# First attention: respacing the score tiles, the max transposes and the output transposes across the tensor and vector engines

A Trainium2 kernel in raw Bass, reviewed for correctness before it was run.

## The reference

~~~python
import numpy as np
import jax
import jax.numpy as jnp
def _softmax(x, axis=-1):
    return jax.nn.softmax(x, axis=axis)
def _gelu(x):
    return jax.nn.gelu(x, approximate=True)
def _silu(x):
    return jax.nn.silu(x)
def _sigmoid(x):
    return jax.nn.sigmoid(x)
def _layernorm(x, axis=-1, eps=1e-05):
    m = jnp.mean(x, axis=axis, keepdims=True)
    v = jnp.var(x, axis=axis, keepdims=True)
    return (x - m) / jnp.sqrt(v + eps)
def _scatter_add(tgt, idx, src, axis=0):
    return tgt.at[idx].add(src)
def _segment_sum(src, seg, n):
    return jax.ops.segment_sum(src, seg, n)
kernel_name = 'mk_seq_preln_d1_jaxref_r4_7795d9'
def setup_inputs(seed: int=0):
    np.random.seed(seed)
    _w = jnp.asarray
    def _L0_attn_setup():
        import jax, jax.numpy as jnp
        import numpy as np
        EMB = 256
        H = 16
        D = EMB // H
        EPS = 1e-05
        SM_SCALE = 1.0
        CAUSAL = True
        NEG = -1e+30
        def _layernorm(t, g, b):
            m = jnp.mean(t, axis=-1, keepdims=True)
            v = jnp.mean(jnp.square(t - m), axis=-1, keepdims=True)
            return (t - m) * jax.lax.rsqrt(v + EPS) * g + b
        key = jax.random.key(seed)
        ks = jax.random.split(key, 8)
        N, L = (2, 512)
        x = jax.random.normal(ks[0], (N, L, EMB), dtype=jnp.float32)
        mask = jnp.ones((N, L), dtype=jnp.int32)
        s = 0.02
        Wq = jax.random.normal(ks[1], (EMB, EMB), dtype=jnp.float32) * s
        Wk = jax.random.normal(ks[2], (EMB, EMB), dtype=jnp.float32) * s
        Wv = jax.random.normal(ks[3], (EMB, EMB), dtype=jnp.float32) * s
        Wo = jax.random.normal(ks[4], (EMB, EMB), dtype=jnp.float32) * s
        bo = jnp.zeros((EMB,), dtype=jnp.float32)
        gq = jnp.ones((D,), dtype=jnp.float32)
        bq = jnp.zeros((D,), dtype=jnp.float32)
        gk = jnp.ones((D,), dtype=jnp.float32)
        bk = jnp.zeros((D,), dtype=jnp.float32)
        return {'x': x, 'mask': mask, 'Wq': Wq, 'Wk': Wk, 'Wv': Wv, 'gq': gq, 'bq': bq, 'gk': gk, 'bk': bk, 'Wo': Wo, 'bo': bo}
    _L0_attn_in = _L0_attn_setup()
    def _L0_ffn_setup():
        import jax, jax.numpy as jnp
        import numpy as np
        B, T, C = (2, 512, 256)
        H, D = (16, 64)
        CR = 8
        R = C // CR
        ROPE = D // 2
        NOPE = D - ROPE
        E, K, I, S = (8, 2, 128, 1)
        THETA = 100000.0
        EPS = 1e-05
        def _rmsnorm(x, w):
            rms = jnp.sqrt(jnp.mean(x * x, axis=-1, keepdims=True) + EPS)
            return w * (x / rms)
        def _rope(xh):
            d = xh.shape[-1]
            t = jnp.arange(xh.shape[2], dtype=jnp.float32)
            freqs = 1.0 / THETA ** (jnp.arange(0, d, 2, dtype=jnp.float32) / d)
            ang = jnp.outer(t, freqs)
            cos, sin = (jnp.cos(ang), jnp.sin(ang))
            xr = xh.reshape(xh.shape[:-1] + (d // 2, 2))
            x0, x1 = (xr[..., 0], xr[..., 1])
            rot = jnp.stack([x0 * cos - x1 * sin, x0 * sin + x1 * cos], axis=-1)
            return rot.reshape(xh.shape)
        def _attention(x, Wq, Wkva, Wkvb, Wo):
            b, t, _ = x.shape
            q = (x @ Wq).reshape(b, t, H, D).transpose(0, 2, 1, 3)
            ckv = x @ Wkva
            kv_latent, k_rope = (ckv[:, :, :R], ckv[:, :, R:])
            kv = (kv_latent @ Wkvb).reshape(b, t, H, NOPE).transpose(0, 2, 1, 3)
            k_rope = jnp.broadcast_to(k_rope[:, None, :, :], (b, H, t, ROPE))
            q_nope, q_rope = (q[..., :NOPE], q[..., NOPE:])
            q = jnp.concatenate([q_nope, _rope(q_rope)], axis=-1)
            k = jnp.concatenate([kv, _rope(k_rope)], axis=-1)
            v = jnp.concatenate([kv, jnp.zeros_like(k_rope)], axis=-1)
            att = jnp.einsum('bhqd,bhkd->bhqk', q, k) / jnp.sqrt(jnp.float32(D))
            mask = jnp.tril(jnp.ones((t, t), dtype=bool))
            att = jnp.where(mask, att, jnp.float32(-jnp.inf))
            att = jax.nn.softmax(att, axis=-1)
            y = jnp.einsum('bhqk,bhkd->bhqd', att, v)
            y = y.transpose(0, 2, 1, 3).reshape(b, t, H * D)
            return y @ Wo
        def _experts(x_flat, Wg, Wu, Wd):
            g = jax.nn.silu(jnp.einsum('nc,eci->nei', x_flat, Wg))
            u = jnp.einsum('nc,eci->nei', x_flat, Wu)
            return jnp.einsum('nei,eic->nec', g * u, Wd)
        def _moe(x, Wgate, expert_bias, Wg, Wu, Wd, sWg, sWu, sWd):
            b, t, c = x.shape
            xf = x.reshape(-1, c)
            shared = jnp.mean(_experts(xf, sWg, sWu, sWd), axis=1)
            logits = xf @ Wgate + expert_bias
            probs = jax.nn.softmax(logits, axis=-1)
            topk_p, topk_i = jax.lax.top_k(probs, K)
            topk_p = topk_p / jnp.sum(topk_p, axis=-1, keepdims=True)
            comb = jnp.sum(jax.nn.one_hot(topk_i, E, dtype=xf.dtype) * topk_p[..., None], axis=1)
            routed = jnp.einsum('ne,nec->nc', comb, _experts(xf, Wg, Wu, Wd))
            return (shared + routed).reshape(b, t, c)
        key = jax.random.key(seed)
        ks = jax.random.split(key, 16)
        w = lambda k, shp: jax.random.normal(k, shp, dtype=jnp.float32) * 0.02
        return {'x': jax.random.normal(ks[0], (B, T, C), dtype=jnp.float32), 'w_ln1': jnp.ones((C,), jnp.float32), 'Wq': w(ks[1], (C, H * D)), 'Wkva': w(ks[2], (C, R + ROPE)), 'Wkvb': w(ks[3], (R, H * NOPE)), 'Wo': w(ks[4], (H * D, C)), 'w_ln2': jnp.ones((C,), jnp.float32), 'Wgate': w(ks[5], (C, E)), 'expert_bias': jnp.zeros((E,), jnp.float32), 'Wg': w(ks[6], (E, C, I)), 'Wu': w(ks[7], (E, C, I)), 'Wd': w(ks[8], (E, I, C)), 'sWg': w(ks[9], (S, C, I)), 'sWu': w(ks[10], (S, C, I)), 'sWd': w(ks[11], (S, I, C))}
    _L0_ffn_in = _L0_ffn_setup()
    _d = {'L0_attn_x': _L0_attn_in['x'], 'L0_attn_mask': _L0_attn_in['mask'], 'L0_attn_Wq': _L0_attn_in['Wq'], 'L0_attn_Wk': _L0_attn_in['Wk'], 'L0_attn_Wv': _L0_attn_in['Wv'], 'L0_attn_gq': _L0_attn_in['gq'], 'L0_attn_bq': _L0_attn_in['bq'], 'L0_attn_gk': _L0_attn_in['gk'], 'L0_attn_bk': _L0_attn_in['bk'], 'L0_attn_Wo': _L0_attn_in['Wo'], 'L0_attn_bo': _L0_attn_in['bo'], 'L0_ffn_w_ln1': _L0_ffn_in['w_ln1'], 'L0_ffn_Wq': _L0_ffn_in['Wq'], 'L0_ffn_Wkva': _L0_ffn_in['Wkva'], 'L0_ffn_Wkvb': _L0_ffn_in['Wkvb'], 'L0_ffn_Wo': _L0_ffn_in['Wo'], 'L0_ffn_w_ln2': _L0_ffn_in['w_ln2'], 'L0_ffn_Wgate': _L0_ffn_in['Wgate'], 'L0_ffn_expert_bias': _L0_ffn_in['expert_bias'], 'L0_ffn_Wg': _L0_ffn_in['Wg'], 'L0_ffn_Wu': _L0_ffn_in['Wu'], 'L0_ffn_Wd': _L0_ffn_in['Wd'], 'L0_ffn_sWg': _L0_ffn_in['sWg'], 'L0_ffn_sWu': _L0_ffn_in['sWu'], 'L0_ffn_sWd': _L0_ffn_in['sWd']}
    _x0 = _d['L0_attn_x']
    _d['L0_attn_x'] = jax.random.normal(jax.random.fold_in(jax.random.key(seed), 1), (16, 512, 256), dtype=_x0.dtype)
    del _x0
    return _d
def reference(L0_attn_x, L0_attn_mask, L0_attn_Wq, L0_attn_Wk, L0_attn_Wv, L0_attn_gq, L0_attn_bq, L0_attn_gk, L0_attn_bk, L0_attn_Wo, L0_attn_bo, L0_ffn_w_ln1, L0_ffn_Wq, L0_ffn_Wkva, L0_ffn_Wkvb, L0_ffn_Wo, L0_ffn_w_ln2, L0_ffn_Wgate, L0_ffn_expert_bias, L0_ffn_Wg, L0_ffn_Wu, L0_ffn_Wd, L0_ffn_sWg, L0_ffn_sWu, L0_ffn_sWd):
    def _L0_attn_ref(x, mask, Wq, Wk, Wv, gq, bq, gk, bk, Wo, bo):
        import jax, jax.numpy as jnp
        import numpy as np
        EMB = 256
        H = 16
        D = EMB // H
        EPS = 1e-05
        SM_SCALE = 1.0
        CAUSAL = True
        NEG = -1e+30
        def _layernorm(t, g, b):
            m = jnp.mean(t, axis=-1, keepdims=True)
            v = jnp.mean(jnp.square(t - m), axis=-1, keepdims=True)
            return (t - m) * jax.lax.rsqrt(v + EPS) * g + b
        N, L, _ = x.shape
        q = (x @ Wq.T).reshape(N, L, H, D).transpose(0, 2, 1, 3)
        k = (x @ Wk.T).reshape(N, L, H, D).transpose(0, 2, 1, 3)
        v = (x @ Wv.T).reshape(N, L, H, D).transpose(0, 2, 1, 3)
        q = _layernorm(q, gq, bq)
        k = _layernorm(k, gk, bk)
        scores = jnp.einsum('nhld,nhmd->nhlm', q, k) * SM_SCALE
        if CAUSAL:
            causal = jnp.tril(jnp.ones((L, L), dtype=bool))
            scores = jnp.where(causal, scores, NEG)
        attn = jax.nn.softmax(scores, axis=-1)
        out = jnp.einsum('nhlm,nhmd->nhld', attn, v)
        out = out.transpose(0, 2, 1, 3).reshape(N, L, EMB)
        return out @ Wo.T + bo
    def _L0_ffn_ref(x, w_ln1, Wq, Wkva, Wkvb, Wo, w_ln2, Wgate, expert_bias, Wg, Wu, Wd, sWg, sWu, sWd):
        import jax, jax.numpy as jnp
        import numpy as np
        B, T, C = (2, 512, 256)
        H, D = (16, 64)
        CR = 8
        R = C // CR
        ROPE = D // 2
        NOPE = D - ROPE
        E, K, I, S = (8, 2, 128, 1)
        THETA = 100000.0
        EPS = 1e-05
        def _rmsnorm(x, w):
            rms = jnp.sqrt(jnp.mean(x * x, axis=-1, keepdims=True) + EPS)
            return w * (x / rms)
        def _rope(xh):
            d = xh.shape[-1]
            t = jnp.arange(xh.shape[2], dtype=jnp.float32)
            freqs = 1.0 / THETA ** (jnp.arange(0, d, 2, dtype=jnp.float32) / d)
            ang = jnp.outer(t, freqs)
            cos, sin = (jnp.cos(ang), jnp.sin(ang))
            xr = xh.reshape(xh.shape[:-1] + (d // 2, 2))
            x0, x1 = (xr[..., 0], xr[..., 1])
            rot = jnp.stack([x0 * cos - x1 * sin, x0 * sin + x1 * cos], axis=-1)
            return rot.reshape(xh.shape)
        def _attention(x, Wq, Wkva, Wkvb, Wo):
            b, t, _ = x.shape
            q = (x @ Wq).reshape(b, t, H, D).transpose(0, 2, 1, 3)
            ckv = x @ Wkva
            kv_latent, k_rope = (ckv[:, :, :R], ckv[:, :, R:])
            kv = (kv_latent @ Wkvb).reshape(b, t, H, NOPE).transpose(0, 2, 1, 3)
            k_rope = jnp.broadcast_to(k_rope[:, None, :, :], (b, H, t, ROPE))
            q_nope, q_rope = (q[..., :NOPE], q[..., NOPE:])
            q = jnp.concatenate([q_nope, _rope(q_rope)], axis=-1)
            k = jnp.concatenate([kv, _rope(k_rope)], axis=-1)
            v = jnp.concatenate([kv, jnp.zeros_like(k_rope)], axis=-1)
            att = jnp.einsum('bhqd,bhkd->bhqk', q, k) / jnp.sqrt(jnp.float32(D))
            mask = jnp.tril(jnp.ones((t, t), dtype=bool))
            att = jnp.where(mask, att, jnp.float32(-jnp.inf))
            att = jax.nn.softmax(att, axis=-1)
            y = jnp.einsum('bhqk,bhkd->bhqd', att, v)
            y = y.transpose(0, 2, 1, 3).reshape(b, t, H * D)
            return y @ Wo
        def _experts(x_flat, Wg, Wu, Wd):
            g = jax.nn.silu(jnp.einsum('nc,eci->nei', x_flat, Wg))
            u = jnp.einsum('nc,eci->nei', x_flat, Wu)
            return jnp.einsum('nei,eic->nec', g * u, Wd)
        def _moe(x, Wgate, expert_bias, Wg, Wu, Wd, sWg, sWu, sWd):
            b, t, c = x.shape
            xf = x.reshape(-1, c)
            shared = jnp.mean(_experts(xf, sWg, sWu, sWd), axis=1)
            logits = xf @ Wgate + expert_bias
            probs = jax.nn.softmax(logits, axis=-1)
            topk_p, topk_i = jax.lax.top_k(probs, K)
            topk_p = topk_p / jnp.sum(topk_p, axis=-1, keepdims=True)
            comb = jnp.sum(jax.nn.one_hot(topk_i, E, dtype=xf.dtype) * topk_p[..., None], axis=1)
            routed = jnp.einsum('ne,nec->nc', comb, _experts(xf, Wg, Wu, Wd))
            return (shared + routed).reshape(b, t, c)
        x = x + _attention(_rmsnorm(x, w_ln1), Wq, Wkva, Wkvb, Wo)
        residual = x
        xn = _rmsnorm(x, w_ln2)
        x_out = _moe(xn, Wgate, expert_bias, Wg, Wu, Wd, sWg, sWu, sWd)
        return residual + x_out
    x = L0_attn_x
    x = x + _L0_attn_ref(_layernorm(x, axis=-1), L0_attn_mask, L0_attn_Wq, L0_attn_Wk, L0_attn_Wv, L0_attn_gq, L0_attn_bq, L0_attn_gk, L0_attn_bk, L0_attn_Wo, L0_attn_bo)
    x = x + _L0_ffn_ref(_layernorm(x, axis=-1), L0_ffn_w_ln1, L0_ffn_Wq, L0_ffn_Wkva, L0_ffn_Wkvb, L0_ffn_Wo, L0_ffn_w_ln2, L0_ffn_Wgate, L0_ffn_expert_bias, L0_ffn_Wg, L0_ffn_Wu, L0_ffn_Wd, L0_ffn_sWg, L0_ffn_sWu, L0_ffn_sWd)
    return x
_drawn_inputs = setup_inputs
def setup_inputs(seed=0):
    import zlib
    import numpy as np
    out = dict(_drawn_inputs(seed))
    spreads = {'L0_attn_gq': (1.0, 0.6),
     'L0_attn_bq': (0.0, 0.8),
     'L0_attn_gk': (1.0, 0.6),
     'L0_attn_bk': (0.0, 0.8),
     'L0_attn_bo': (0.0, 0.1),
     'L0_ffn_w_ln1': (1.0, 0.6),
     'L0_ffn_w_ln2': (1.0, 0.6),
     'L0_ffn_expert_bias': (0.0, 0.8)}
    factors = {'L0_ffn_Wq': 8.0,
     'L0_ffn_Wkva': 8.0,
     'L0_ffn_Wkvb': 8.0,
     'L0_ffn_Wo': 8.0,
     'L0_ffn_Wgate': 8.0,
     'L0_ffn_Wg': 8.0,
     'L0_ffn_Wu': 8.0,
     'L0_ffn_Wd': 8.0,
     'L0_ffn_sWg': 8.0,
     'L0_ffn_sWu': 8.0,
     'L0_ffn_sWd': 8.0}
    for name, (base, spread) in spreads.items():
        noise = np.random.default_rng([zlib.crc32(name.encode()), seed]).standard_normal(out[name].shape)
        drawn = base * np.exp(spread * noise) if base else spread * noise
        out[name] = jnp.asarray(drawn.astype(out[name].dtype))
    for name, factor in factors.items():
        out[name] = (out[name] * factor).astype(out[name].dtype)
    return out
~~~

## The kernel before

This version passed the check below.

Parts that the change does not touch are left out, as marked.

~~~python
from contextlib import ExitStack
import numpy as np
import concourse.bass as bass
from concourse import mybir
F32 = mybir.dt.float32
F32R = mybir.dt.float32r
BF16 = mybir.dt.bfloat16
ALU = mybir.AluOpType
ACT = mybir.ActivationFunctionType
AX = mybir.AxisListType
P = 128
NB, L, C = 16, 512, 256
NT = L // P
KC = C // P
H = 16
D = C // H
HP = 32
G = 4
NG = H // G
M = 1
NM = G // M
SPLITS = 6
SLOTS = 8
SD = SPLITS * D
R = 32
DK = 2 * R
E, I = 8, 128
NE = E + 1
EPS = 1e-5
UNITS = NG * NT
FILLS = 11
CHUNKS = 10
S_RING, ST_RING, PAIRS = 3, 3, 3
FILL_AT = ((0, 1), (2, 3), (4, 5), (6, 7), (8,), (9,), (10,), (), (), ())
BLOCKS = NG * NT * (NT + 1) // 2
ACT_COPIES = tuple(n in (2, 5, 8) for n in range(NT * (NT + 1) // 2))
def acts(n):
    return ACT_COPIES[n % len(ACT_COPIES)]
def act_count(n):
    return sum(acts(i) for i in range(n))
ACT_BLOCKS = act_count(BLOCKS)
DVE_BLOCKS = BLOCKS - ACT_BLOCKS
ORDER = (0, 1, 2, 3)
def tile_of(u):
    return ORDER[u % NT]
def first_block(u):
    return u // NT * NT * (NT + 1) // 2 + sum(j + 1 for j in ORDER[:u % NT])
def fill(f):
    if f == 0:
        return 0, (0, 1, 2, 3)
    if f < 3:
        return 1, (2 * f - 2, 2 * f - 1)
    return (2, (f - 3,)) if f < 7 else (3, (f - 7,))
class Signal:
    def __init__(self, sem, per_batch, before=0):
        self.sem, self.per_batch, self.before = sem, per_batch, before
    def at(self, b, n):
        return b * self.per_batch + (self.before + n)
def build(nc, t):
    ctx = ExitStack()
    with ctx:
        _build(nc, ctx, t)
def _build(nc, ctx, dram):
    base = (nc.sbuf_base + 63) // 64 * 64
    place = [base]
    def at(name, shape, dt, offset):
        return nc.alloc_sbuf_tensor_at(name, shape, dt, offset=offset)
    def size(shape, dt):
        n = 2 if dt == BF16 else 4
        for s in shape[1:]:
            n *= s
        return (n + 63) // 64 * 64
    def new(name, shape, dt):
        x = at(name, shape, dt, place[0])
        place[0] += size(shape, dt)
        return x
    wqkv = new("wqkv", [P, 2, KC, 3 * C], F32R)
    woa = new("woa", [P, 2, KC, C], F32R)
    wq2 = new("wq2", [P, 2, KC, H * DK], F32R)
    wkv = new("wkv", [P, 2, KC, 3 * R], F32R)
    wob = new("wob", [P, 2, NG, C], F32R)
    wgu = new("wgu", [P, 2, NE, KC, 2 * I], F32R)
    wd = new("wd", [P, 2, NE, C], F32R)
    wgate = new("wgate", [P, 2, KC, E], F32R)
    ident = new("ident", [P, P], F32)
    ident16 = new("ident16", [P, P], BF16)
    mask16 = new("mask16", [P, P], BF16)
    maskt16 = new("maskt16", [P, P], BF16)
    cosq = new("cosq", [P, NT, R], F32)
    sinq = new("sinq", [P, NT, R], F32)
    coskt = new("coskt", [P, L], F32)
    gam = new("gam", [P, 2, D], F32)
    bet = new("bet", [P, 2, D], F32)
    bo = new("bo", [P, C], F32)
    ebias = new("ebias", [P, E], F32)
    below = new("below", [P, E, E], F32)
    expo = new("expo", [P, NT], F32)
    stats = new("stats", [P, 3, NT, 6], F32)
    mv = new("mv", [P, 3, NT, 2], F32)
    var = new("var", [P, 3, 2, NT], F32)
    rstd = new("rstd", [P, 3, 2, NT], F32)
    squares = new("squares", [P, NT], F32)
    ssq = new("ssq", [P, 2, 2 * H], F32)
    lnv = new("lnv", [P, 2, 2 * H], F32)
    rq = new("rq", [P, 2, 4, 2 * H], F32)
    negmax = new("negmax", [P, UNITS, G], F32)
    nm1 = new("nm1", [P, NG, G, NT], F32)
    nms = new("nms", [P, 2, 2, G * NT], BF16)
    nmt = new("nmt", [2 * G * NT, 2, P], BF16)
    sums = new("sums", [P, UNITS, G], F32)
    rsum = new("rsum", [P, UNITS, G], F32)
    lg = new("lg", [P, NT, E], F32)
    lmax = new("lmax", [P, NT], F32)
    lsh = new("lsh", [P, NT, E], F32)
    pexp = new("pexp", [P, NT, E], F32)
    cmp1 = new("cmp1", [P, NT, E, E], F32)
    cmp2 = new("cmp2", [P, NT, E, E], F32)
    rank = new("rank", [P, NT, E], F32)
    chosen = new("chosen", [P, NT, E], F32)
    den = new("den", [P, NT], F32)
    rden = new("rden", [P, NT], F32)
    comb = new("comb", [P, NT, E], F32)
    arena = place[0]
    x_in = new("x_in", [P, NT, C], F32)
    x1 = new("x1", [P, NT, C], F32)
    xp = new("xp", [P, NT, C], F32)
    region_x = place[0]
    xn = new("xn", [P, NT, C], F32)
    xth = new("xth", [P, KC, L], F32R)
# ... lines 130 to 186 left out
    scores = ctx.enter_context(nc.psum_tensor("scores", [P, 4, 512], F32))
    bank = [scores[:, i] for i in range(4)]
    bank += [ctx.enter_context(nc.psum_tensor(f"bank{i}", [P, 512], F32))[:, :] for i in range(4, 8)]
    def sem(name):
        return ctx.enter_context(nc.semaphore(name))
# ... lines 192 to 237 left out
    qt_dve = Signal(sem("qt_dve"), 2 * NT)
    s1_psum = Signal(sem("s1_psum"), NG * FILLS)
    max1_ready = Signal(sem("max1_ready"), NG * FILLS)
    nms_ready = Signal(sem("nms_ready"), 2 * NG)
    nmt_psum = Signal(sem("nmt_psum"), NG)
# ... lines 243 to 287 left out
    DVE_LINKS, POOL_LINKS, ACT_LINKS = 28, 18, 4
# ... lines 289 to 309 left out
    XT = (xth, xtl)
    EARLY = (1, 0, 1, 2)
    KV_STEP = 0
    TOKEN_BANK = (2, 4, 4)
    TERMS = ((0, 0), (0, 1), (1, 0))
    SPLIT = ((r_woa, woa, 0), (r_d, wd, 0), (r_qkv, wqkv, 1), (r_wq2, wq2, 2), (r_kva, wkv, 3), (r_wobf, wob, 4),
# ... lines 316 to 459 left out
    def _(pe):
# ... lines 461 to 478 left out
                    if t == NT - 1:
                        ins.then_inc(xt_psum.sem, 1)
        def hi_split(b, stage):
            pe.wait_ge(xth_ready.sem, xth_ready.at(b, (stage + 1) * KC))
        def lo_split(b, stage):
            pe.wait_ge(xtl_ready.sem, xtl_ready.at(b, (stage + 1) * KC))
        def project_qk(b, t):
            for m, (x_, w_) in enumerate(TERMS):
                if t == 0 and m == 2:
                    lo_split(b, 0)
                for k in range(KC):
                    ins = mm(bank[t][:, :], XT[x_][:, k, t * P:(t + 1) * P], wqkv[:, w_, k, 0:2 * C],
                             start=m == 0 and k == 0, stop=m == 2 and k == KC - 1)
            ins.then_inc(qk_psum.sem, 1)
        def project_v(b, t):
            if t == 0:
                pe.wait_ge(down_added.sem, down_added.at(b, 0))
            for m, (x_, w_) in enumerate(TERMS):
                for k in range(KC):
                    ins = mm(bank[4 + t][:, 0:C], XT[x_][:, k, t * P:(t + 1) * P], wqkv[:, w_, k, 2 * C:3 * C],
                             start=m == 0 and k == 0, stop=m == 2 and k == KC - 1)
            ins.then_inc(v_psum.sem, 1)
        def transpose_stack(b, t):
            pe.wait_ge(stack_ready.sem, stack_ready.at(b, t + 1))
            if t < 2:
                pe.wait_ge(pad_ready.sem, pad_ready.at(b, 2 * t + 2))
            for quad in range(4):
                n = 4 * t + quad
                if n >= 4:
                    copied = stackt_dve if quad % 2 else stackt_act
                    pe.wait_ge(copied.sem, copied.at(b, (n - 4) // 2 + 1))
                else:
                    pe.wait_ge(v_ready.sem, v_ready.at(b, quad + 1))
                out = bank[4 + quad].bitcast(BF16)
                for i in range(8):
                    ins = nc.tensor.transpose(out[:, i * P:(i + 1) * P],
                                              stk[:, t % 2, quad * 8 + i].rearrange("p s d -> p (s d)"), ident16[:, :])
                ins.then_inc(stackt_psum.sem, 1)
        def score_first(b, g, f):
            j, heads = fill(f)
            n = g * FILLS + f
            keys = (j + 1) * P
            out = bank[n % S_RING]
            if n >= S_RING:
                pe.wait_ge(max1_ready.sem, max1_ready.at(b, n - S_RING + 1))
            for i, q in enumerate(heads):
                h = g * G + q
                mm(out[:, i * keys:(i + 1) * keys], qkt[0:SD, h, j * P:(j + 1) * P], qkt[0:SD, H + h, 0:keys], start=i == 0, stop=False)
            r = len(heads)
            diag = out[:, 0:r * keys].rearrange("p (r k) -> p r k", r=r)[:, :, keys - P:keys]
            mm(diag, ident16[:, :], mask16[:, :].unsqueeze(1).to_broadcast([P, r, P]), start=False, stop=True).then_inc(s1_psum.sem, 1)
        def transpose_max(b, g):
            pe.wait_ge(nms_ready.sem, nms_ready.at(b, 2 * g + 2))
            if g >= 2:
                pe.wait_ge(otok_ready.sem, otok_ready.at(b, g - 1))
            nc.tensor.transpose(bank[7].bitcast(BF16)[0:2 * G * NT, 0:P], nms[:, g % 2].rearrange("p a c -> p (a c)"),
                                ident16[:, :]).then_inc(nmt_psum.sem, 1)
        def score_keys(b, g, c):
            pair, kind = divmod(c, 5)
            m = g * CHUNKS + c
            out = bank[S_RING + m % ST_RING]
            if c == 0:
                pe.wait_ge(rows_moved.sem, rows_moved.at(b, 2 * 16 * (g + 1)))
            if m >= ST_RING:
                pe.wait_ge(exp1_ready.sem, exp1_ready.at(b, m - ST_RING + 1))
            h = g * G + 2 * pair
            blocks = out.rearrange("p (r k) -> p r k", r=NT)
            def keys(h, i):
                return qkt[:, H + h, i * P:(i + 1) * P]
            if kind < 2:
                mm(out[:, :], keys(h + kind, 0), qkt[:, h + kind, :], start=True, stop=False)
                diag = blocks[:, 0:1]
            elif kind < 4:
                mm(out[:, 0:3 * P], keys(h + kind - 2, 1), qkt[:, h + kind - 2, P:L], start=True, stop=False)
                mm(out[:, 3 * P:L], keys(h + kind - 2, 3), qkt[:, h + kind - 2, 3 * P:L], start=False, stop=False)
                diag = blocks[:, 0:4:3]
            else:
                mm(out[:, 0:2 * P], keys(h, 2), qkt[:, h, 2 * P:L], start=True, stop=False)
                mm(out[:, 2 * P:L], keys(h + 1, 2), qkt[:, h + 1, 2 * P:L], start=False, stop=False)
                diag = blocks[:, 0:4:2]
            r = diag.shape[1]
            mm(diag, ident16[:, :], maskt16[:, :].unsqueeze(1).to_broadcast([P, r, P]), start=False, stop=True).then_inc(st1_psum.sem, 1)
        def weigh_first(b, g, i):
            if i == 0:
                pe.wait_ge(exp1_ready.sem, exp1_ready.at(b, (g + 1) * CHUNKS))
                if g > 0:
                    pe.wait_ge(osb1_ready.sem, osb1_ready.at(b, g))
            for q in range(G):
                p = pt1[:, (2 * g + q // 2) % PAIRS]
                e = q % 2
                prob_ = (p[:, e, :], p[:, 2 + e, 0:3 * P], p[:, 4, e * 2 * P:(e + 1) * 2 * P], p[:, 2 + e, 3 * P:L])[i]
                ins = mm(bank[6][q * HP:(q + 1) * HP, i * P:L], va[:, i, g * G + q], prob_, start=i == 0, stop=i == NT - 1)
            if i == NT - 1:
                ins.then_inc(pv1_done.sem, 1)
        def attend_first(b):
            for f in range(FILLS):
                score_first(b, 0, f)
            transpose_max(b, 0)
            for g in range(NG):
                for c in range(CHUNKS):
                    score_keys(b, g, c)
                    if g + 1 < NG:
                        for f in FILL_AT[c]:
                            score_first(b, g + 1, f)
                    if g > 0 and c in (2, 3):
                        weigh_first(b, g - 1, 2 * c - 4)
                        weigh_first(b, g - 1, 2 * c - 3)
                    if g == 3 and c == 2:
                        transpose_tok(b, 0)
                    if g > 0 and c == 6:
                        transpose_out(b, g - 1)
                    if g + 1 < NG and c == 8:
                        transpose_max(b, g + 1)
            for i in range(NT):
                weigh_first(b, NG - 1, i)
            project_first(b, 0)
            transpose_out(b, NG - 1)
            transpose_tok(b, 1)
            project_first(b, 1)
        def score(b, u, part):
            g, j = u // NT, tile_of(u)
            n = (j + 1) * P
            m = max(n, 2 * P)
            for q in range(M * part, M * part + M):
                h = g * G + q
                if u > 0:
                    pe.wait_ge(prob_ready.sem, prob_ready.at(b, (u - 1) * G + q + 1))
                tok = qt[:, h, j * P:(j + 1) * P]
                mm(bank[q][:, 0:m], tok, khh[:, 0:m], start=True, stop=False)
                mm(bank[q][:, 0:m], tok, kll[:, 0:m], start=False, stop=False)
                ins = mm(bank[q][:, n - P:n], ident16[:, :], mask16[:, :], start=False, stop=True)
            ins.then_inc(s_psum.sem, 1)
        def transpose_prob(b, u, blocks):
            if 0 in blocks:
                pe.wait_ge(prob_ready.sem, prob_ready.at(b, (u + 1) * G))
            for i in blocks:
                n = first_block(u) + i
                if n >= 2:
                    pe.wait_ge(*block_copied(b, n - 2))
                for q in range(G):
                    ins = nc.tensor.transpose(bank[4 + n % 2][:, q * P:(q + 1) * P], prob[:, u % 2, q, i * P:(i + 1) * P], ident[:, :])
                ins.then_inc(probt_psum.sem, 1)
        def weigh_values(b, u):
            g, j = u // NT, tile_of(u)
            if u % NT == 0 and g > 0:
                pe.wait_ge(osb_ready.sem, osb_ready.at(b, g))
            for i in range(j + 1):
                pe.wait_ge(*block_copied(b, first_block(u) + i))
                for q in range(G):
                    ins = mm(bank[6][q * HP:(q + 1) * HP, j * P:(j + 1) * P], vb[:, i], probt[:, u % 2, i, q * P:(q + 1) * P],
                             start=i == 0, stop=i == j)
            ins.then_inc(pv_done.sem, 1)
        def transpose_out(b, g):
            pe.wait_ge(osb1_ready.sem, osb1_ready.at(b, g + 1))
            if g < 2:
                pe.wait_ge(nmt_copied.sem, nmt_copied.at(b, g + 2))
            elif g == 2:
                pe.wait_ge(o1l_ready.sem, o1l_ready.at(b, 1))
            else:
                pe.wait_ge(otok_ready.sem, otok_ready.at(b, g))
            for j in range(NT):
                ins = nc.tensor.transpose(bank[7][:, j * P:(j + 1) * P], osb[:, j * P:(j + 1) * P], ident[:, :])
            ins.then_inc(outt_psum.sem, 1)
        def transpose_tok(b, k):
            pe.wait_ge(otok_ready.sem, otok_ready.at(b, 2 * k + 2))
            if k == 0:
                pe.wait_ge(nmt_copied.sem, nmt_copied.at(b, NG))
            for t in range(NT):
                ins = nc.tensor.transpose(bank[7][:, t * P:(t + 1) * P], otok[:, t, k * P:(k + 1) * P], ident[:, :])
            ins.then_inc(o1_psum.sem, 1)
        def project_first(b, k):
            for t in range(NT):
                if t == 0:
                    pe.wait_ge(o1h_ready.sem, o1h_ready.at(b, k + 1))
                    pe.wait_ge(o1l_ready.sem, o1l_ready.at(b, k + 1))
                for m, (x_, w_) in enumerate(TERMS):
                    ins = mm(bank[t][:, 0:C], (o1h, o1l)[x_][:, k, t * P:(t + 1) * P], woa[:, w_, k],
                             start=m == 0 and k == 0, stop=m == 2 and k == KC - 1)
                if k == KC - 1:
                    ins.then_inc(y_psum.sem, 1)
        def transpose_sums(b, g):
            pe.wait_ge(rexp_ready.sem, rexp_ready.at(b, g + 1))
            if g > 0:
                pe.wait_ge(onm_ready.sem, onm_ready.at(b, g))
            for j in range(NT):
                ins = nc.tensor.transpose(bank[7][:, ORDER[j] * P:(ORDER[j] + 1) * P], rexp[:, j].rearrange("p q r -> p (q r)"), ident[:, :])
            ins.then_inc(rsumt_psum.sem, 1)
        def attend(b):
            for part in range(NM):
                score(b, 0, part)
            for u in range(UNITS):
                if u + 1 < UNITS:
                    for part in range(NM):
                        score(b, u + 1, part)
                early = EARLY[tile_of(u)]
                transpose_prob(b, u, range(early))
                if u > 0:
                    weigh_values(b, u - 1)
                    if u % NT == 0:
                        transpose_sums(b, u // NT - 1)
                transpose_prob(b, u, range(early, tile_of(u) + 1))
            transpose_sums(b, NG - 1)
            weigh_values(b, UNITS - 1)
            project_out(b, range(NG - 2))
            project_out(b, range(NG - 2, NG))
        def project_out(b, groups):
            for t in range(NT):
                for g in groups:
# ... lines 687 to 689 left out
                    for m, (x_, w_) in enumerate(TERMS):
                        ins = mm(bank[t][:, 0:C], (oth, otl)[x_][:, g, t * P:(t + 1) * P], wob[:, w_, g],
                                 start=m == 0 and g == 0, stop=m == 2 and g == NG - 1)
                if g == NG - 1:
                    ins.then_inc(y_psum.sem, 1)
        def project_kv(b):
            for m, (x_, w_) in enumerate(TERMS):
                for k in range(KC):
                    ins = mm(bank[6][0:3 * R, :], wkv[:, w_, k], XT[x_][:, k], start=m == 0 and k == 0, stop=m == 2 and k == KC - 1)
            ins.then_inc(kv_psum.sem, 1)
        def project_q(b, n):
            t, w = divmod(n, 2)
            if n >= 4:
                pe.wait_ge(nope_ready.sem, nope_ready.at(b, n - 3))
                pe.wait_ge(rot_ready.sem, rot_ready.at(b, n - 3))
            for m, (x_, w_) in enumerate(TERMS):
                if n == 0 and m == 2:
                    lo_split(b, 1)
                for k in range(KC):
                    ins = mm(bank[n % 4][:, :], XT[x_][:, k, t * P:(t + 1) * P], wq2[:, w_, k, w * 512:(w + 1) * 512],
                             start=m == 0 and k == 0, stop=m == 2 and k == KC - 1)
            ins.then_inc(q_psum.sem, 1)
        def transpose_q(b, n):
# ... lines 713 to 723 left out
        def gate_up(b, e):
# ... lines 725 to 729 left out
            for w in range(2):
                for m, (x_, w_) in enumerate(TERMS):
                    for k in range(KC):
                        ins = mm(bank[2 * s + w][:, :], wgu[:, w_, e, k, w * I:(w + 1) * I], XT[x_][:, k],
                                 start=m == 0 and k == 0, stop=m == 2 and k == KC - 1)
            ins.then_inc(gate_up_psum.sem, 1)
        def down(b, e):
# ... lines 737 to 747 left out
        def sequence(b, last):
# ... lines 749 to 782 left out
            for m, (x_, w_) in enumerate(TERMS):
                if m == 2:
                    lo_split(b, 2)
                for k in range(KC):
                    ins = mm(bank[3][0:E, :], wgate[:, w_, k], XT[x_][:, k], start=m == 0 and k == 0, stop=m == 2 and k == KC - 1)
            ins.then_inc(gatet_psum.sem, 1)
            pe.wait_ge(gatet_copied.sem, gatet_copied.at(b, 1))
# ... lines 790 to 805 left out
    def _(act):
# ... lines 807 to 836 left out
        def attend_first(b):
            for g in range(NG):
                for c in range(CHUNKS):
                    exp_first(b, g, c)
                    if g > 0 and c == 4:
                        copy_out_first(b, g - 1)
                    if g == 3 and c == 2:
                        split_first(b, 0)
            copy_out_first(b, NG - 1)
# ... lines 846 to 872 left out
        def attend(b):
            for u in range(UNITS + 1):
                mine = []
                if u < UNITS:
                    for part in range(NM // 2):
                        exps(b, u, part)
                if u % NT == 1 and u > NT:
                    copy_out(b, u // NT - 1)
                if 0 < u <= UNITS:
# ... lines 882 to 885 left out
                for i in mine:
                    copy_block(b, u - 1, i)
                if u % NT == 2 and u > NT:
                    split_out(b, u // NT - 1)
            copy_out(b, NG - 1)
# ... lines 891 to 969 left out
                act.wait_ge(hid_ready.sem, hid_ready.at(b, e + 1))
                if e >= 2:
                    act.wait_ge(down_psum.sem, down_psum.at(b, 2 * (e - 1)))
                copy(hidh[:, s], hid[:, s]).then_inc(hidh_ready.sem, 1)
            if not last:
                split_tokens(b + 1, 0)
            act.preload_act_table_set("natural_log_exp_and_others")
            chain.end(last)
        split_tokens(0, 0)
        with act.Fori(0, NB - 1) as b:
            sequence(b, last=False)
        sequence(NB - 1, last=True)
    @block.vector
    def _(dve):
        chain = Chain(dve, dve_link, DVE_LINKS)
        tt, ts, stt = nc.vector.tensor_tensor, nc.vector.tensor_scalar, nc.vector.scalar_tensor_tensor
        def scale(*ins):
            ins[-1].then_inc(scaled, 1)
        dve.wait_ge(raw_loaded, n_raw[0])
        nc.vector.reduce_sum(r_sum[:, :, :], r_qkv[:, :, 0:2 * C].rearrange("p k (h d) -> p k h d", d=D), axis=AX.X).then_inc(centred, 1)
        dve.wait_ge(centred, 1)
        ts(r_sum[:, :, :], r_sum[:, :, :], 1.0 / D, None, ALU.mult).then_inc(centred, 1)
        dve.wait_ge(centred, 2)
        for k in range(KC):
            v = r_qkv[:, k, 0:2 * C].rearrange("p (h d) -> p h d", d=D)
            ins = tt(v, v, r_sum[:, k].unsqueeze(2).to_broadcast([P, 2 * H, D]), ALU.subtract)
        scale(ins)
        dve.wait_ge(folded_psum, 1)
        nc.vector.tensor_copy(maskt16[:, :], bank[4].bitcast(BF16)[:, 0:P])
        for k in range(KC):
            gain = r_ln[:, 0, k:k + 1]
            ts(r_wq2[:, k, :, 0:R], bank[k].rearrange("p (h r) -> p h r", h=H), gain, DK ** -0.5, ALU.mult, ALU.mult)
            ins = ts(r_wq2[:, k, :, R:DK], r_wqr[:, k], gain, DK ** -0.5, ALU.mult, ALU.mult)
        scale(ins)
        for k in range(KC):
            ins = ts(r_kva[:, k, 0:DK], r_kva[:, k, 0:DK], r_ln[:, 0, k:k + 1], None, ALU.mult)
        ins.then_inc(centred, 1)
        dve.wait_ge(centred, 3)
        ts(r_kva[:, :, DK:DK + R:2], r_kva[:, :, R + 1:DK:2], -1.0, None, ALU.mult)
        scale(nc.vector.tensor_copy(r_kva[:, :, DK + 1:DK + R:2], r_kva[:, :, R:DK:2]))
        for g in range(NG):
            ins = nc.vector.tensor_copy(r_wobf[:, g], bank[2 + g // 2][:, (g % 2) * C:(g % 2 + 1) * C])
        scale(ins)
        for k in range(KC):
            ins = ts(r_gu[:, :, k], r_gu[:, :, k], r_ln[:, 1, k:k + 1], None, ALU.mult)
        scale(ins)
        for k in range(KC):
            ins = ts(r_gate[:, k], r_gate[:, k], r_ln[:, 1, k:k + 1], None, ALU.mult)
        scale(ins)
        for n, (raw, w, _) in enumerate(SPLIT):
            dve.wait_ge(hi_ready, n + 1)
            raw_ = raw[tuple([slice(None)] * len(raw.shape))]
            tt(flat(w[:, 1]), flat(raw_), flat(w[:, 0]).bitcast(F32), ALU.subtract).then_inc(weights_ready, 1)
        def tile_stats(stage, src, t):
            return nc.vector.bn_stats(stats[:, stage, t], src[:, t])
        def moments(stage, last):
            chain.link(last)
            settle(dve, dve_passed)
            for t in range(NT):
                ins = nc.vector.bn_aggr(mv[:, stage, t], stats[:, stage, t])
            chain.link(ins)
        def split_tokens(b, stage):
            for k in range(KC):
                dve.wait_ge(xth_ready.sem, xth_ready.at(b, stage * KC + k + 1))
                tt(xtl[:, k], bank[TOKEN_BANK[stage] + k][:, :], xth[:, k].bitcast(F32), ALU.subtract).then_inc(xtl_ready.sem, 1)
        def copy_stack(b, t):
            for quad in (1, 3):
                dve.wait_ge(stackt_psum.sem, stackt_psum.at(b, 4 * t + quad + 1))
                nc.vector.tensor_copy(qkt[:, quad * 8:(quad + 1) * 8, t * P:(t + 1) * P],
                                      bank[4 + quad].bitcast(BF16).rearrange("p (h t) -> p h t", h=8)).then_inc(stackt_dve.sem, 1)
        def copy_q(b, n):
            m = 2 * n + 1
            dve.wait_ge(qt_psum.sem, qt_psum.at(b, m + 1))
            nc.vector.tensor_copy(qt[:, 4 * (m % 4):4 * (m % 4) + 4, (m // 4) * P:(m // 4 + 1) * P],
                                  bank[(4, 5, 7)[m % 3]].rearrange("p (h t) -> p h t", h=4)).then_inc(qt_dve.sem, 1)
        def max_first(b, g, f):
            j, heads = fill(f)
            n = g * FILLS + f
            r, keys = len(heads), (j + 1) * P
            dve.wait_ge(s1_psum.sem, s1_psum.at(b, n + 1))
            nc.vector.tensor_reduce(nm1[:, g, heads[0]:heads[0] + r, j], bank[n % S_RING][:, 0:r * keys].rearrange("p (r k) -> p r k", r=r),
                                    axis=AX.X, op=ALU.max, negate=True).then_inc(max1_ready.sem, 1)
        def split_max(b, g):
            dve.wait_ge(max1_ready.sem, max1_ready.at(b, (g + 1) * FILLS))
            both = nms[:, g % 2]
            full = nm1[:, g].rearrange("p h j -> p (h j)")
            nc.vector.tensor_copy(both[:, 0], full).then_inc(nms_ready.sem, 1)
            dve.wait_ge(nms_ready.sem, nms_ready.at(b, 2 * g + 1))
            tt(both[:, 1], full, both[:, 0], ALU.subtract).then_inc(nms_ready.sem, 1)
        def copy_max(b, g):
            dve.wait_ge(nmt_psum.sem, nmt_psum.at(b, g + 1))
            if g >= 2:
                dve.wait_ge(rows_moved.sem, rows_moved.at(b, 2 * 16 * (g - 1)))
            nc.vector.tensor_copy(nmt[:, g % 2], bank[7].bitcast(BF16)[0:2 * G * NT, 0:P]).then_inc(nmt_copied.sem, 1)
        def attend_first(b):
            for g in range(NG + 1):
                if g < NG:
                    for f in range(FILLS):
                        max_first(b, g, f)
                    split_max(b, g)
                if g == NG:
                    low_first(b, 0)
                if g >= 2:
                    normalise_first(b, g - 2)
                if g < NG:
                    copy_max(b, g)
            normalise_first(b, NG - 1)
            low_first(b, 1)
        def maxima(b, u, part):
            n = (tile_of(u) + 1) * P
            dve.wait_ge(s_psum.sem, s_psum.at(b, u * NM + part + 1))
            nc.vector.tensor_reduce(negmax[:, u, M * part:M * part + M], scores[:, M * part:M * part + M, 0:n], axis=AX.X,
                                    op=ALU.max, negate=True).then_inc(negmax_ready.sem, 1)
        def copy_block(b, u, i):
            n = first_block(u) + i
            dve.wait_ge(probt_psum.sem, probt_psum.at(b, n + 1))
            if u >= 2:
                dve.wait_ge(pv_done.sem, pv_done.at(b, u - 1))
            nc.vector.tensor_copy(probt[:, u % 2, i], bank[4 + n % 2][:, :]).then_inc(probt_dve.sem, 1)
        def invert_sums(b, g):
            dve.wait_ge(prob_ready.sem, prob_ready.at(b, (g + 1) * NT * G))
            nc.vector.reciprocal(rsum[:, g * NT:(g + 1) * NT], sums[:, g * NT:(g + 1) * NT]).then_inc(rsum_ready.sem, 1)
        def normalise_first(b, g):
            dve.wait_ge(outt_psum.sem, outt_psum.at(b, g + 1))
            out = bank[7].rearrange("p (t h d) -> p t h d", t=NT, h=G)
            nc.vector.reciprocal(rs1[:, :, :], out[:, :, :, D]).then_inc(rs1_ready.sem, 1)
            dve.wait_ge(rs1_ready.sem, rs1_ready.at(b, g + 1))
            tt(otok[:, :, g * G * D:(g + 1) * G * D].rearrange("p t (h d) -> p t h d", h=G), out[:, :, :, 0:D],
               rs1[:, :, :].unsqueeze(3).to_broadcast([P, NT, G, D]), ALU.mult).then_inc(otok_ready.sem, 1)
        def low_first(b, k):
            dve.wait_ge(o1h_ready.sem, o1h_ready.at(b, k + 1))
            tt(o1l[:, k], bank[7][:, :], o1h[:, k].bitcast(F32), ALU.subtract).then_inc(o1l_ready.sem, 1)
        def normalise_out(b, g):
            dve.wait_ge(rsumt_psum.sem, rsumt_psum.at(b, g + 1))
            dve.wait_ge(osb_ready.sem, osb_ready.at(b, g + 1))
            if g > 0:
                dve.wait_ge(otl_ready.sem, otl_ready.at(b, g))
            tt(onm[:, :], bank[7][:, :], osb[:, :], ALU.mult).then_inc(onm_ready.sem, 1)
        def attend(b):
            for u in range(UNITS + 1):
                if u < UNITS:
                    for part in range(NM):
                        maxima(b, u, part)
                mine = []
                if u > 0:
                    mine = [i for i in range(tile_of(u - 1) + 1) if not acts(first_block(u - 1) + i)]
                if u > 0 and u % NT == 0:
                    invert_sums(b, u // NT - 1)
                for i in mine:
                    copy_block(b, u - 1, i)
                if u % NT == 1 and u > NT:
                    normalise_out(b, u // NT - 1)
            normalise_out(b, NG - 1)
            dve.wait_ge(oth_ready.sem, oth_ready.at(b, NG))
            tt(otl[:, NG - 1], onm[:, :], oth[:, NG - 1].bitcast(F32), ALU.subtract).then_inc(otl_ready.sem, 1)
        def add_out(b, a, to, residual):
            for t in range(NT + 1):
                if t < NT:
                    dve.wait_ge(y_psum.sem, y_psum.at(b, a * NT + t + 1))
                    tt(to[:, t], bank[t][:, 0:C], residual[:, t], ALU.add).then_inc(y_added.sem, 1)
                if a == 0 and t > 0:
                    dve.wait_ge(y_added.sem, y_added.at(b, t))
                    ins = tile_stats(1, to, t - 1)
            if a == 0:
                moments(1, ins)
        def first_stats(b, t):
            if t == 0:
                dve.wait_ge(x_loaded.sem, x_loaded.at(b, 16))
            return tile_stats(0, x_in, t)
        def first_variance(b, ins):
            moments(0, ins)
            ts(var[:, 0, 0], mv[:, 0, :, 1], EPS, None, ALU.add).then_inc(var_ready.sem, 1)
        def first_norm(b, t):
            if t == 0:
                dve.wait_ge(rstd_ready.sem, rstd_ready.at(b, 1))
            ts(xn[:, t], x_in[:, t], mv[:, 0, t, 0:1], rstd[:, 0, 0, t:t + 1], ALU.subtract, ALU.mult).then_inc(xn_ready.sem, 1)
        def sequence(b, last):
            chain.start(b)
            for step in range(NT + 3):
                t = step
                if t < NT:
                    s = t % 2
                    dve.wait_ge(sq_ready.sem, sq_ready.at(b, t + 1))
                    chain.link(nc.vector.reduce_sum(ssq[:, s], sq[:, s].rearrange("p (h d) -> p h d", d=D), axis=AX.X))
                    ts(ssq[:, s], ssq[:, s], 1.0 / D, EPS, ALU.mult, ALU.add).then_inc(ssq_ready.sem, 1)
                t = step - 1
                if 0 <= t < NT:
                    s = t % 2
                    dve.wait_ge(rq_ready.sem, rq_ready.at(b, t + 1))
                    tt(qn[:, s].rearrange("p (h d) -> p h d", d=D), bank[t].rearrange("p (h d) -> p h d", d=D),
                       rq[:, s, 3].unsqueeze(2).to_broadcast([P, 2 * H, D]), ALU.mult).then_inc(qn_ready.sem, 1)
                if t == 0:
                    v = qn[:, s].rearrange("p (w h d) -> p w h d", w=2, h=H)
                    dve.wait_ge(qn_ready.sem, qn_ready.at(b, 1))
                    chain.link(tt(v, v, gam[:, :, :].unsqueeze(2).to_broadcast([P, 2, H, D]), ALU.mult))
                    tt(v, v, bet[:, :, :].unsqueeze(2).to_broadcast([P, 2, H, D]), ALU.add).then_inc(qhat_ready.sem, 1)
                t = step - 2
                if 0 <= t < NT:
                    s = t % 2
                    dve.wait_ge(part1_ready.sem, part1_ready.at(b, t + 1))
                    rv = res1[:, s].rearrange("p (h d) -> p h d", d=D)
# ... lines 1171 to 1232 left out
            FIRST = 2
# ... lines 1234 to 1277 left out
def kernel(**inputs):
# ... lines 1279 to 1308 left out
    for name, v in arrays.items():
        dram[name] = nc.dram_tensor(f"in_{name}", v.shape, mybir.dt.from_np(v.dtype), kind="ExternalInput").ap()
    dram["x"] = dram["x_rows"].rearrange("(n l) c -> n l c", l=L)
    dram["out"] = nc.dram_tensor("out_rows", (NB * L, C), F32, kind="ExternalOutput").ap()
# ... lines 1313 to 1316 left out
~~~

## The change

The first attention layer runs its row-maximum scores (`score_first`) a fixed distance ahead of the transposed score chunks, one flat sequence of 44 tiles instead of a burst per group. `AHEAD = 6` and the new `FILL_AT` spread eleven fills evenly over the ten chunks of a group, so that VectorE always has maxima to take while TensorE works on `score_keys`. The max transposes move to chunk 6, the output transposes to chunk 8 and the first token transpose to chunk 1 of the last group. VectorE's loop is flattened the same way, with `copy_max` and `normalise_first` placed between maxima.

~~~diff
--- before.py
+++ after.py
@@ -30,9 +30,10 @@
 UNITS = NG * NT
 FILLS = 11
 CHUNKS = 10
 S_RING, ST_RING, PAIRS = 3, 3, 3
-FILL_AT = ((0, 1), (2, 3), (4, 5), (6, 7), (8,), (9,), (10,), (), (), ())
+AHEAD = 6
+FILL_AT = (1, 1, 1, 1, 1, 2, 1, 1, 1, 1)
 BLOCKS = NG * NT * (NT + 1) // 2
 ACT_COPIES = tuple(n in (2, 5, 8) for n in range(NT * (NT + 1) // 2))
 def acts(n):
     return ACT_COPIES[n % len(ACT_COPIES)]
@@ -570,26 +571,28 @@
                 ins = mm(bank[6][q * HP:(q + 1) * HP, i * P:L], va[:, i, g * G + q], prob_, start=i == 0, stop=i == NT - 1)
             if i == NT - 1:
                 ins.then_inc(pv1_done.sem, 1)
         def attend_first(b):
-            for f in range(FILLS):
-                score_first(b, 0, f)
-            transpose_max(b, 0)
+            ahead = FILLS + AHEAD
+            for n in range(ahead):
+                score_first(b, *divmod(n, FILLS))
+                if n == FILLS + 2:
+                    transpose_max(b, 0)
             for g in range(NG):
                 for c in range(CHUNKS):
                     score_keys(b, g, c)
-                    if g + 1 < NG:
-                        for f in FILL_AT[c]:
-                            score_first(b, g + 1, f)
+                    for n in range(ahead, min(ahead + FILL_AT[c], NG * FILLS)):
+                        score_first(b, *divmod(n, FILLS))
+                    ahead += FILL_AT[c]
+                    if g == NG - 1 and c == 1:
+                        transpose_tok(b, 0)
                     if g > 0 and c in (2, 3):
                         weigh_first(b, g - 1, 2 * c - 4)
                         weigh_first(b, g - 1, 2 * c - 3)
-                    if g == 3 and c == 2:
-                        transpose_tok(b, 0)
-                    if g > 0 and c == 6:
+                    if g + 1 < NG and c == 6:
+                        transpose_max(b, g + 1)
+                    if g > 0 and c == 8:
                         transpose_out(b, g - 1)
-                    if g + 1 < NG and c == 8:
-                        transpose_max(b, g + 1)
             for i in range(NT):
                 weigh_first(b, NG - 1, i)
             project_first(b, 0)
             transpose_out(b, NG - 1)
@@ -1061,19 +1064,22 @@
             if g >= 2:
                 dve.wait_ge(rows_moved.sem, rows_moved.at(b, 2 * 16 * (g - 1)))
             nc.vector.tensor_copy(nmt[:, g % 2], bank[7].bitcast(BF16)[0:2 * G * NT, 0:P]).then_inc(nmt_copied.sem, 1)
         def attend_first(b):
-            for g in range(NG + 1):
-                if g < NG:
-                    for f in range(FILLS):
-                        max_first(b, g, f)
+            for n in range(NG * FILLS):
+                g, f = divmod(n, FILLS)
+                max_first(b, g, f)
+                if f == FILLS - 1:
                     split_max(b, g)
-                if g == NG:
+                if f == 2 and g > 0:
+                    copy_max(b, g - 1)
+                if f == 5 and g > 1:
+                    normalise_first(b, g - 2)
+            copy_max(b, NG - 1)
+            for g in range(NG - 2, NG):
+                if g == NG - 1:
                     low_first(b, 0)
-                if g >= 2:
-                    normalise_first(b, g - 2)
-                if g < NG:
-                    copy_max(b, g)
+                normalise_first(b, g - 1)
             normalise_first(b, NG - 1)
             low_first(b, 1)
         def maxima(b, u, part):
             n = (tile_of(u) + 1) * P
~~~

## The check

The check is the build for the chip, then a run in the instruction-level simulator with its race detector on. The run must end, and the outputs must be finite and agree with the reference within bounds. The ways it can end:

A. it passes
B. a data race: two accesses to the same memory (SBUF, PSUM or DRAM) that nothing orders, a PSUM bank conflict among them
C. a semaphore race: a wait that different increments can meet, or an increment or clear that is not ordered with a wait and can change what the wait sees
D. deadlock or hang: instructions wait on each other for ever, whether the build finds the cycle, the simulator stops, or the run times out
E. NaN or inf turns up in an output or on the way
F. wrong values: finite, but they differ from the reference by more than the check allows
G. a read of memory that was never written or still holds another tile's data, or an access out of bounds
H. the build refuses the kernel: no space, an operand or instruction that the hardware rules do not allow, or a check of the builder such as low-precision accumulation
I. the chip stops the program with an error

## The review, before the run

Both engines are in-order, so the main risk is that their new program orders disagree. Tiles are numbered n = 11g + f. In batch 0, `max1_ready` is n+1 once tile n's maximum is done.

**Fill counts.** `FILL_AT` sums to 11 and `ahead` starts at 17. Loop g=0 therefore issues tiles 17..27, g=1 issues 28..38, and g=2 issues 39..43. The `min(..., NG * FILLS)` clamp stops there. All 44 tiles are issued once, in order. Safe.

**Prologue.** `transpose_max(b, 0)` follows score 13. It needs `nms_ready` 2, which `split_max(0)` gives after maximum 10. VectorE takes maxima 11, 12 and 13 and then runs `copy_max(0)`, by which time PE has passed score 13. Score 16 needs maximum 13. Safe.

**Loop g=0.** `transpose_max(1)` follows score 24 at c=6 and needs `nms_ready` 4, from after maximum 21. `copy_max(1)` runs after maximum 24. Safe. Bank 7 is free for it because `copy_max(0)` precedes `split_max(1)` in VectorE order. `nms` and `nmt` alternate on `g % 2` with the same waits as before.

**Loop g=1, the least trusted place.** On VectorE, `if f == 5 and g > 1: normalise_first(b, g - 2)` fires after tile 27 (g=2, f=5). It begins with `dve.wait_ge(outt_psum.sem, outt_psum.at(b, g + 1))`, a wait for 1.

- The only producer is `transpose_out(b, 0)`, which PE now issues at g=1, c=8, after score 37.
- The ring holds three banks. `score_first` waits for `max1_ready.at(b, n - S_RING + 1)`, so score 31 (g=1, c=3) needs 29.
- VectorE is parked after maximum 27 with `max1_ready` at 28. Maximum 28 comes after `normalise_first(0)` in its program.
- PE therefore gets through scores 28, 29 and 30 (which need 26, 27 and 28) and stops at score 31, five chunks before the transpose that VectorE awaits.

This is a cycle: PE waits for maximum 28, and VectorE waits for `transpose_out(0)`. ACT cannot break it, since `exp_first` only consumes `score_keys` and does not increment `max1_ready` or `outt_psum`.

**A second cycle, on PE alone.** `transpose_max` keeps `if g >= 2: pe.wait_ge(otok_ready.sem, otok_ready.at(b, g - 1))`. `transpose_max(2)` is now issued at g=1, c=6 and waits for `otok_ready` 1. That is `normalise_first(0)`, which needs `transpose_out(0)` at c=8, two chunks later on the same engine. In the old order the output transpose came at c=6 and the max transpose at c=8, so the wait could be met. Moving `normalise_first` on VectorE alone would not cure this.

**Later damage, not reached.**
- `normalise_first(1)` is called twice, once at g=3, f=5 and once in the tail loop at g=2. `rs1_ready` and `otok_ready` would each gain five increments a batch where the waits in view count one per group.
- `transpose_out(0)` waits for `nmt_copied` 2, which no longer covers the `transpose_max(2)` result now placed before it in bank 7.

**Other items checked.**
- - Score banks 0–2, chunk banks 3–5 and value bank 6 keep their waits (`max1_ready`, `exp1_ready`, `osb1_ready`).
- `rows_moved` still gates `score_keys` at c=0, and `copy_max(1)` is reached before VectorE stalls.
- No shape, dtype, allocation or numeric expression changes, so nothing new should trouble the build's operand rules or accuracy.
- No unordered access shows up in the part that executes before the stall.

The stall is in batch 0 and does not depend on timing. An earlier complaint, from the race detector for example, could change what is reported first.

A 1%, B 2%, C 1%, D 94%, E 0%, F 1%, G 0%, H 1%, I 0%.

Forecast: D

## The result

The version deadlocked.

~~~text
DeadlockException: Deadlock detected!
simulate(): machine quiescent with 46 timeline(s) still parked — deadlock:
  core 0 I-1174: parked on DeviceAcquire { device: Engine { engine: PE, component: WAIT_STAGE }, role: OTHER, parts: DeviceParts { mask: 65535, mode: 0 } }
  core 0 I-1174: parked on SemWait { wait: SyncWait { sync_type: semaphore, id: 148, ant_name: Some("max1_ready"), wait_mode: sem_ge_reg, wait_value: None, wait_reg: Some("PE_tmp_1171") }, receive_overhead_ns: 29 }
  core 0 I-1175: parked on DeviceAcquire { device: Engine { engine: PE, component: WAIT_STAGE }, role: OTHER, parts: DeviceParts { mask: 65535, mode: 0 } }
  core 0 I-1176: parked on DeviceAcquire { device: Engine { engine: PE, component: WAIT_STAGE }, role: OTHER, parts: DeviceParts { mask: 65535, mode: 0 } }
  core 0 I-1177: parked on DeviceAcquire { device: Engine { engine: PE, component: WAIT_STAGE }, role: OTHER, parts: DeviceParts { mask: 65535, mode: 0 } }
  core 0 I-1178: parked on DeviceAcquire { device: Engine { engine: PE, component: WAIT_STAGE }, role: OTHER, parts: DeviceParts { mask: 65535, mode: 0 } }
  core 0 I-1179: parked on DeviceAcquire { device: Engine { engine: PE, component: WAIT_STAGE }, role: OTHER, parts: DeviceParts { mask: 65535, mode: 0 } }
  core 0 I-1180: parked on DeviceAcquire { device: Engine { engine: PE, component: WAIT_STAGE }, role: OTHER, parts: DeviceParts { mask: 65535, mode: 0 } }
  core 0 I-1181: parked on DeviceAcquire { device: Engine { engine: PE, component: WAIT_STAGE }, role: OTHER, parts: DeviceParts { mask: 65535, mode: 0 } }
  core 0 I-1183: parked on DeviceAcquire { device: Engine { engine: PE, component: ISSUE_QUEUE }, role: OTHER, parts: DeviceParts { mask: 65535, mode: 0 } }
  core 0 I-215: parked on SemWait { wait: SyncWait { sync_type: semaphore, id: 151, ant_name: Some("nmt_copied"), wait_mode: sem_ge_reg, wait_value: None, wait_reg: Some("SP_tmp_212") }, receive_overhead_ns: 0 }
  core 0 I-384: parked on SemWait { wait: SyncWait { sync_type: semaphore, id: 109, ant_name: Some("var_ready"), wait_mode: sem_ge_reg, wait_value: None, wait_reg: Some("Pool_tmp_312") }, receive_overhead_ns: 35 }
  core 0 I-386: parked on DeviceAcquire { device: Engine { engine: Pool, component: WAIT_STAGE }, role: OTHER, parts: DeviceParts { mask: 65535, mode: 0 } }
  core 0 I-5023: parked on SemWait { wait: SyncWait { sync_type: semaphore, id: 153, ant_name: Some("st1_psum"), wait_mode: sem_ge_reg, wait_value: None, wait_reg: Some("Activation_tmp_5020") }, receive_overhead_ns: 8 }
[cut]
~~~

## The repair

A later version passed the same check. Against the failing version:

~~~diff
--- before.py
+++ after.py
@@ -524,20 +524,22 @@
                 pe.wait_ge(max1_ready.sem, max1_ready.at(b, n - S_RING + 1))
             for i, q in enumerate(heads):
                 h = g * G + q
                 mm(out[:, i * keys:(i + 1) * keys], qkt[0:SD, h, j * P:(j + 1) * P], qkt[0:SD, H + h, 0:keys], start=i == 0, stop=False)
             r = len(heads)
             diag = out[:, 0:r * keys].rearrange("p (r k) -> p r k", r=r)[:, :, keys - P:keys]
             mm(diag, ident16[:, :], mask16[:, :].unsqueeze(1).to_broadcast([P, r, P]), start=False, stop=True).then_inc(s1_psum.sem, 1)
         def transpose_max(b, g):
             pe.wait_ge(nms_ready.sem, nms_ready.at(b, 2 * g + 2))
-            if g >= 2:
-                pe.wait_ge(otok_ready.sem, otok_ready.at(b, g - 1))
+            if g == NG - 1:
+                pe.wait_ge(otok_ready.sem, otok_ready.at(b, 1))
+            elif g > 0:
+                pe.wait_ge(nmt_copied.sem, nmt_copied.at(b, g))
             nc.tensor.transpose(bank[7].bitcast(BF16)[0:2 * G * NT, 0:P], nms[:, g % 2].rearrange("p a c -> p (a c)"),
                                 ident16[:, :]).then_inc(nmt_psum.sem, 1)
         def score_keys(b, g, c):
             pair, kind = divmod(c, 5)
             m = g * CHUNKS + c
             out = bank[S_RING + m % ST_RING]
             if c == 0:
                 pe.wait_ge(rows_moved.sem, rows_moved.at(b, 2 * 16 * (g + 1)))
             if m >= ST_RING:
@@ -628,19 +630,19 @@
             for i in range(j + 1):
                 pe.wait_ge(*block_copied(b, first_block(u) + i))
                 for q in range(G):
                     ins = mm(bank[6][q * HP:(q + 1) * HP, j * P:(j + 1) * P], vb[:, i], probt[:, u % 2, i, q * P:(q + 1) * P],
                              start=i == 0, stop=i == j)
             ins.then_inc(pv_done.sem, 1)
         def transpose_out(b, g):
             pe.wait_ge(osb1_ready.sem, osb1_ready.at(b, g + 1))
             if g < 2:
-                pe.wait_ge(nmt_copied.sem, nmt_copied.at(b, g + 2))
+                pe.wait_ge(nmt_copied.sem, nmt_copied.at(b, g + 3))
             elif g == 2:
                 pe.wait_ge(o1l_ready.sem, o1l_ready.at(b, 1))
             else:
                 pe.wait_ge(otok_ready.sem, otok_ready.at(b, g))
             for j in range(NT):
                 ins = nc.tensor.transpose(bank[7][:, j * P:(j + 1) * P], osb[:, j * P:(j + 1) * P], ident[:, :])
             ins.then_inc(outt_psum.sem, 1)
         def transpose_tok(b, k):
             pe.wait_ge(otok_ready.sem, otok_ready.at(b, 2 * k + 2))
@@ -1066,25 +1068,24 @@
             nc.vector.tensor_copy(nmt[:, g % 2], bank[7].bitcast(BF16)[0:2 * G * NT, 0:P]).then_inc(nmt_copied.sem, 1)
         def attend_first(b):
             for n in range(NG * FILLS):
                 g, f = divmod(n, FILLS)
                 max_first(b, g, f)
                 if f == FILLS - 1:
                     split_max(b, g)
                 if f == 2 and g > 0:
                     copy_max(b, g - 1)
-                if f == 5 and g > 1:
-                    normalise_first(b, g - 2)
+                if f == 4 and g == NG - 1:
+                    normalise_first(b, 0)
             copy_max(b, NG - 1)
-            for g in range(NG - 2, NG):
-                if g == NG - 1:
-                    low_first(b, 0)
-                normalise_first(b, g - 1)
+            normalise_first(b, 1)
+            low_first(b, 0)
+            normalise_first(b, 2)
             normalise_first(b, NG - 1)
             low_first(b, 1)
         def maxima(b, u, part):
             n = (tile_of(u) + 1) * P
             dve.wait_ge(s_psum.sem, s_psum.at(b, u * NM + part + 1))
             nc.vector.tensor_reduce(negmax[:, u, M * part:M * part + M], scores[:, M * part:M * part + M, 0:n], axis=AX.X,
                                     op=ALU.max, negate=True).then_inc(negmax_ready.sem, 1)
         def copy_block(b, u, i):
             n = first_block(u) + i
~~~

## Which parts matter

Each of these was run through the same check:

- only the part of the repair at lines 533 to 534 (from `if g >= 2:`) of the failing version: deadlocked, as before
- only the part of the repair at lines 637 to 637 (from `pe.wait_ge(nmt_copied.sem, nmt_copied.at(b, g + 2))`) of the failing version: deadlocked, as before
- only the part of the repair at lines 1075 to 1081 (from `if f == 5 and g > 1:`) of the failing version: deadlocked, as before
- the repair without its part at lines 533 to 534 (from `if g >= 2:`) of the failing version: deadlocked, as before
- the repair without its part at lines 637 to 637 (from `pe.wait_ge(nmt_copied.sem, nmt_copied.at(b, g + 2))`) of the failing version: failed with a data race ("PsumBankConflict: PSUM bank conflict (core 0): PE WRITE(bank7) and the earlier DVE READ(bank7) both use PSUM bank 7, partitions 0-31, and nothing orders them: the earlier instruction is DVE instruction #131 and engine PE is only synchronized with DVE instructions through #129. Two engines may not access one 2048-byte PSUM bank within the same 32-partition quadrant at the same time, reads included and whether or not their bytes overlap (here partitions 0-31 on DVE and 0-127 on PE): the bank is one single-ported RAM per partition and the hardware does not ")
- the repair without its part at lines 1075 to 1081 (from `if f == 5 and g > 1:`) of the failing version: deadlocked, as before

## Why

**The cause.** The change reordered PE and VectorE separately, and the two orders contradict each other. Number the tiles n = 11g + f in the first batch.

**First cycle, the one the run hit.**
- VectorE order: maximum 27 (g=2, f=5), then `normalise_first(b, 0)` from `if f == 5 and g > 1:`, then maximum 28. That call begins by waiting for `outt_psum` 1.
- PE order: in loop g=1, scores 28, 29 and 30 fall at c = 0, 1, 2 and score 31 at c=3. `transpose_out(b, 0)`, the only source of `outt_psum` 1, follows score 37 at c=8.
- Score 31 waits for `max1_ready` 31 − 3 + 1 = 29. With maximum 27 done the count is 28.

PE stops at score 31, waiting for maximum 28. VectorE stands before maximum 28, waiting for a transpose behind score 31. The tool shows PE parked on `max1_ready`. VectorE's own line is not in the printed part. ACT parked on `st1_psum` and SP on `nmt_copied` agree with PE and VectorE having stopped.

**Second cycle.** `transpose_max(b, 2)` now stands at g=1, c=6 and waits for `otok_ready` 1. That comes from `normalise_first(0)`, which needs `transpose_out(0)` at c=8, later on PE. `transpose_max(b, 3)` at g=2, c=6 has the same fault: it waits for `otok_ready` 2, which needs `transpose_out(1)` at g=2, c=8.

**What the repair does.** It has three parts, and none works alone.
- **Lines 1075–1081** move `normalise_first(b, 0)` to after maximum 37. A VectorE wait after maximum n cannot be met by PE work placed behind score n+4. `transpose_out(0)` follows score 37 and precedes score 41, so it qualifies. The in-loop call of `normalise_first(1)` goes too. After maximum 38 it would have waited for `transpose_out(1)`, while PE stopped at score 42 (g=2, c=3), so it was a further cycle. Removing it also ends the double call. The repair without this part deadlocked.
- **Lines 533–534** remove the `otok_ready` wait for g=2 and lower it to 1 for g=3, which is the only normalisation that must have read bank 7 by then. The repair without this part deadlocked. There, VectorE's `copy_max(2)` (after maximum 35) waits for `transpose_max(2)`, and `normalise_first(0)` lies behind that copy.
- **Line 637** has nothing to do with the deadlock, but cures a real fault that the deadlock hid. `transpose_max(g+2)` now precedes `transpose_out(g)` in bank 7, so three and four copies must be done, not two and three. Without it the run ended in a PSUM bank conflict: VectorE reads partitions 0–31, the rows `copy_max` reads, and PE writes 0–127. For `transpose_out(0)`, score 37 orders PE only behind maximum 34, while `copy_max(2)` follows maximum 35. The printed gap from #129 to #131 fits that count.

The parts are a cure, not a silencing: each wait they change or move now names work that does not lie behind it.

**Kept.** `AHEAD`, `FILL_AT`, `transpose_tok` at c=1 and the new chunk positions stay in the repaired version.

**Not settled.** The new `nmt_copied.at(b, g)` wait in `transpose_max` looks implied by `nms_ready`, since `copy_max(g-1)` precedes `split_max(g)` on VectorE. No run separates it. Nor does any run separate the later position of `normalise_first(0)` from the removed duplicate call within lines 1075–1081. The wait lines of the partial runs are not printed.

## On a chip

The deadlock would hang a chip as well: the code fixes each engine's order, and the Trainium skill's "Debugging Trainium Hangs" names an unsatisfiable set of semaphore waits as a cause of hangs. The bank 7 race behind it could also do harm if reached, since the skill's "PSUM — Partial Sum Buffer" reports a hardware error and wrong data for two engines on one bank and quadrant at the same time. Nothing was run on a chip.

## The review in hindsight

The review was right. The deciding step was to measure the lead in ring slots: "score 31 (g=1, c=3) needs 29" against `max1_ready` at 28, with `transpose_out(0)` only after score 37. The tool's PE line, parked on `max1_ready`, agrees with that.

Two further claims were borne out by the partial runs. "Moving `normalise_first` on VectorE alone would not cure this" matches the run of lines 1075–1081 alone, which deadlocked. The remark that `nmt_copied` 2 no longer covers `transpose_max(2)` in bank 7 matches the PSUM conflict that appeared without line 637.

There are two real gaps, without effect on the forecast. Under "Later damage" the in-loop `normalise_first(1)` is treated only as a double increment. Counted the same way as the first, it deadlocks before any second call: after maximum 38, PE stops at score 42 while `transpose_out(1)` lies at g=2, c=8. The wait of `transpose_max(3)` for `otok_ready` 2 is a cycle of the same kind as that of `transpose_max(2)`, and it was not listed. The heading "on PE alone" is also loose, because that cycle runs through VectorE's `normalise_first`.

## What to carry to other kernels

When work is reordered on two in-order engines that share a ring, turn each wait of the consumer into a position in the producer's order. With three slots, as here, a VectorE wait placed after maximum n cannot be met by PE work placed behind score n+4. When two users of one PSUM bank swap places, recompute every wait count that guards the bank, in both directions: one stale count made a cycle here and another made a bank conflict. A deadlock hides what lies behind it, so go on checking the later waits after the first cycle is found.
